# A change to a kernel

A Trainium2 kernel in raw Bass. Each change is traced through the code before it is run; then its result is given, and at the end why.

## The inputs

The reference program's inputs, by name, type and shape:

~~~text
x: float32 [32, 32, 256]
ctx_1024: float32 [32, 257, 256]
mask_1x1xSxS2_ik1: int32 [1, 1, 32, 257]
L0_xattn_wq: float32 [256, 256]
L0_xattn_bq: float32 [256]
L0_xattn_wk: float32 [256, 256]
L0_xattn_bk: float32 [256]
L0_xattn_wv: float32 [256, 256]
L0_xattn_bv: float32 [256]
L0_xattn_wo: float32 [256, 256]
L0_xattn_bo: float32 [256]
L0_attn_Wq: float32 [256, 256]
L0_attn_Wk: float32 [256, 256]
L0_attn_Wv: float32 [256, 256]
L0_attn_norm_w: float32 [8, 32]
L0_attn_Wo: float32 [256, 256]
L0_attn_bo: float32 [256]
L0_attn_diff_weight: float32 []
L0_ffn_router_w: float32 [8, 256]
L0_ffn_gate_w: float32 [8, 256, 512]
L0_ffn_gate_b: float32 [8, 512]
L0_ffn_up_w: float32 [8, 256, 512]
L0_ffn_up_b: float32 [8, 512]
L0_ffn_down_w: float32 [8, 512, 256]
L0_ffn_down_b: float32 [8, 256]
~~~

## The kernel

This version passes the check below. Parts that the changes do not touch are left out, as marked.

~~~python
from contextlib import ExitStack
import concourse.bass as bass
from concourse import mybir
ALU = mybir.AluOpType
ACT = mybir.ActivationFunctionType
AX = mybir.AxisListType
F32 = mybir.dt.float32
I32 = mybir.dt.int32
U32 = mybir.dt.uint32
P = 128
D = 256
DC = D // P
B = 32
S = 32
K = 257
KM = 256
KT = KM // P
H = 16
HD = D // H
GH = P // S
G = H // GH
HH = H // DC
T = B * S // P
BT = P // S
E = 8
F = 512
FT = F // P
TOK = B * S
TOPK = 2
# ... lines 30 to 37 stand in the diff
NCH = TOK // 512
MASKED = 10000.0
BIG = 3.0e38
# ... lines 41 to 47 stand in the diff
    def __call__(self, ins):
        self.n += 1
        ins.then_inc(self.sem, 1)
        self.eng.wait_ge(self.sem, self.base + self.n)
def tile_loop(eng, steps, per_tile, body):
# ... lines 53 to 63 stand in the diff
                      v_tail_d, expert_x, slots, out):
    with ExitStack() as ctx:
        def sb(name, shape, dt=F32):
            return ctx.enter_context(nc.sbuf_tensor(name, shape, dt))
        def sem(name):
            return ctx.enter_context(nc.semaphore(name))
        bank = [ctx.enter_context(nc.psum_tensor(f"bank{i}", [P, 512], F32)) for i in range(8)]
# ... lines 71 to 76 left out
        neg_half = sb("neg_half", [P, T])
# ... lines 78 to 80 left out
        sq, sk, sv, so = (sb(n, [P, DC, D]) for n in ("sq", "sk", "sv", "so"))
        wr = sb("wr", [P, DC, E])
        cols = sb("cols", [P, 4, DC])
# ... lines 84 to 87 left out
        one_m_dw = sb("one_m_dw", [P, 1])
# ... lines 89 to 93 left out
        mask_i = sb("mask_i", [P, K], I32)
        masked = sb("masked", [P, K])
# ... lines 96 to 122 left out
        at = [0]
        def piece(n):
            at[0] += n
            assert at[0] <= work.shape[1], at[0]
            return work[:, at[0] - n:at[0]]
        s_m = [piece(K) for g in range(G)]
# ... lines 129 to 141 stand in the diff
        q_flat = qT[:, :, :].rearrange("p c n -> p (c n)")
        bias_b = [q_flat[:, i * 2 * F:(i + 1) * 2 * F].rearrange("p (f n k) -> p n f k", f=FT, n=2)
# ... lines 144 to 156 left out
        o_sum = sb("o_sum", [P, DC, P])
        oT = sb("oT", [P, DC, P])
        x1 = sb("x1", [P, D])
        x1b = sb("x1b", [P, D])
        x1b_last = sb("x1b_last", [P, D])
        stats = sb("stats", [P, 6])
        mv = sb("mv", [P, 2])
        rstd = sb("rstd", [P, 1])
        xn1 = sb("xn1", [P, D])
        xn1T = sb("xn1T", [P, DC, P])
        qk1 = sb("qk1", [P, 2, DC, P])
# ... lines 168 to 176 left out
        o1T = sb("o1T", [P, DC, P])
        o1_sq = sb("o1_sq", [P, DC, P])
        ms = sb("ms", [P, 1])
        rms = sb("rms", [P, 1])
# ... lines 181 to 184 left out
        xn2 = sb("xn2", [P, D])
# ... lines 186 to 193 left out
        chosen_sum = sb("chosen_sum", [P, E])
# ... lines 195 to 204 left out
        before = sb("before", [P, P])
        ones_sq = sb("ones_sq", [P, P])
# ... lines 207 to 211 left out
        slot_f = sb("slot_f", [P, TOPK])
        slot_u = sb("slot_u", [P, TOPK], U32)
# ... lines 214 to 219 stand in the diff
        block_no = sb("block_no", [P, NB])
        count_i = sb("count_i", [P, E], I32)
# ... lines 222 to 227 left out
        whole = sb("whole", [P, E])
        early = sb("early", [P, E])
        done = sb("done", [P, E])
        base = sb("base", [P, E])
# ... lines 232 to 238 left out
        small_in, wq_in, wk_in, wv_in, wo_in, self_in, tail_in = (
            sem(n) for n in ("small_in", "wq_in", "wk_in", "wv_in", "wo_in", "self_in", "tail_in"))
        x_in = [sem(f"x_in{i}") for i in range(2)]
# ... lines 242 to 250 stand in the diff
        rows_in = [sem(f"rows_in{i}") for i in range(2)]
        bias_in = [sem(f"bias_in{i}") for i in range(2)]
        pool_steps, dve_steps, act_steps = sem("pool_steps"), sem("dve_steps"), sem("act_steps")
# ... lines 254 to 258 left out
        k_ps, k_evac, v_ps, v_evac, batch_ready = (
            sem(n) for n in ("k_ps", "k_evac", "v_ps", "v_evac", "batch_ready"))
        s_ps, s_masked, exp_done, inv_ready = (sem(n) for n in ("s_ps", "s_masked", "exp_done", "inv_ready"))
        bias_ps, bias_ready = sem("bias_ps"), sem("bias_ready")
        head_dims_ready = sem("head_dims_ready")
        pT_ps, pT0_evac, pT1_evac, o_ps, o_evac = (
            sem(n) for n in ("pT_ps", "pT0_evac", "pT1_evac", "o_ps", "o_evac"))
        spread_ready, spread_ps, oT_ready = (sem(n) for n in ("spread_ready", "spread_ps", "oT_ready"))
        y_ps, var1_ready, rstd1_ready, xn1_ready, x1T_ps, x1T_evac = (
            sem(n) for n in ("y_ps", "var1_ready", "rstd1_ready", "xn1_ready", "x1T_ps", "x1T_evac"))
        qk1_ps, qk1_evac, q1_bd_ready, v1_ps, v1_evac, s1_ps = (
            sem(n) for n in ("qk1_ps", "qk1_evac", "q1_bd_ready", "v1_ps", "v1_evac", "s1_ps"))
        s1_ready, exp1_done, attT_ready, o1_ps, o1_evac, y1_ps, ms_ready, rms_ready = (
            sem(n) for n in ("s1_ready", "exp1_done", "attT_ready", "o1_ps", "o1_evac", "y1_ps", "ms_ready", "rms_ready"))
        var2_ready, rstd2_ready, xn2_ready, x2T_ps, x2T_evac, lg_ps, lg_evac = (
            sem(n) for n in ("var2_ready", "rstd2_ready", "xn2_ready", "x2T_ps", "x2T_evac", "lg_ps", "lg_evac"))
        lg_centred, lg_exp, chosen_ready, gates_ready, rank_ps, gT_ready, slots_ready, seed_ps, y0_ready = (
            sem(n) for n in ("lg_centred", "lg_exp", "chosen_ready", "gates_ready", "rank_ps", "gT_ready",
                             "slots_ready", "seed_ps", "y0_ready"))
        q1_bd_half_ready = sem("q1_bd_half_ready")
        p1_fac_ready, att_ready = sem("p1_fac_ready"), sem("att_ready")
        zeros_ready, count_ps, table_ready = (sem(n) for n in ("zeros_ready", "count_ps", "table_ready"))
        xgT_ps, xgT_evac, gate_ps, gate_ready, up_ps, up_ready = (
            sem(n) for n in ("xgT_ps", "xgT_evac", "gate_ps", "gate_ready", "up_ps", "up_ready"))
# ... lines 283 to 285 left out
        def settle(eng):
            eng.nop(nofuse=True)
# ... lines 288 to 291 left out
        def _(sp):
# ... lines 293 to 322 left out
            def load_expert(e, part, signal):
                at_e = (E - 1 - e) * EW + part * DC * F
                src, n = ((gate_w, DC), (up_w, DC), (down_w, FT))[part]
                sp.dma_start(arena[:, bass.ds(at_e, DC * F)].rearrange("p (c f) -> p c f", c=n),
                             src.rearrange("e (c p) f -> p e c f", p=P)[:, bass.ds(e, 1), :, :].squeeze(1)
                             ).then_inc(signal, 16)
            def store_xn2(t, signal):
                sp.wait_ge(xn2_ready, t + 1)
                sp.dma_start(expert_x[bass.ds(t * P, P), :], xn2[:, :]).then_inc(signal, 16)
            def store_y0(t, signal):
                sp.wait_ge(y0_ready, t + 1)
                sp.dma_start(out[bass.ds(t * P, P), :], y0[:, :]).then_inc(signal, 16)
# ... lines 335 to 344 left out
            def load_ids(n):
                if n >= 3:
                    sp.wait_ge(xgT_ps, n - 2)
                row = sp.value_load(table[0:1, 2, n:n + 1], min_val=0, max_val=SLOTS - P)
                sp.dma_start(ids_i[:, n, :], slots[bass.ds(row, P), :]).then_inc(ids_in[n % 3], 16)
# ... lines 350 to 367 left out
            with sp.Fori(3, 7) as s:
                body(s)
                for part in range(3):
# ... lines 371 to 410 stand in the diff
        @block.gpsimd
        def _(pool):
# ... lines 413 to 452 left out
            def prepare_ahead(t, j):
                b = t * BT + j
                if not (isinstance(b, int) and b == 0):
                    pool.wait_ge(s_ps, 4 * b)
                prepare(b + BT - 1, (j - 1) % BT)
# ... lines 458 to 485 left out
            def close_att(t):
                pool.wait_ge(p1_fac_ready, t - 1)
                step(g.tensor_tensor(s1[:, :, :], s1[:, :, :],
                                     p1_fac[:, :].unsqueeze(2).to_broadcast([P, H, S]), ALU.mult))
                p1_v = s1[:, :, :].rearrange("p (h i) k -> p h i k", i=2)
# ... lines 491 to 499 stand in the diff
                step(g.tensor_scalar(rstd2[:, :], mv2[:, 1:2], LN_EPS, None, ALU.add))
                g.tensor_tensor(rstd2[:, :], rstd2[:, :], neg_half[:, 0:1], ALU.pow).then_inc(rstd2_ready, 1)
            def close_slots(t, signal):
                pool.wait_ge(slots_ready, t - 1)
# ... lines 504 to 529 left out
            def body(t, cross, attend, close):
# ... lines 531 to 534 left out
                if close:
# ... lines 536 to 542 stand in the diff
                if attend:
                    attend_rstd(t)
# ... lines 545 to 593 stand in the diff
        @block.tensor
        def _(pe):
            step = Steps(pe, None)
            mm = nc.tensor.matmul
            def first(t, n=0):
# ... lines 599 to 697 left out
            def weigh(t, j):
# ... lines 699 to 712 left out
                ins.then_inc(o_ps, 1)
# ... lines 714 to 727 stand in the diff
                if n in NSTAGE:
                    pe.wait_ge(table_ready, NSTAGE.index(n) + 2)
                return pe.value_load(table[0:1, 1, n:n + 1], min_val=0, max_val=(E - 1) * EW)
            def block_gate(n, w):
# ... lines 732 to 738 left out
            def block_up(n, w):
                if n >= 1:
                    pe.wait_ge(up_ready, n)
                for c in range(DC):
                    ins = mm(bank[1][:, :], xgT[:, c, :], arena[:, bass.ds(w + (DC + c) * F, F)],
                             start=(c == 0), stop=(c == DC - 1))
                ins.then_inc(up_ps, 1)
# ... lines 746 to 760 left out
            def close_weigh(t):
# ... lines 762 to 770 left out
                             attT_bd[:, h, :, :].rearrange("p b q -> p (b q)"), start=True, stop=True)
# ... lines 772 to 780 stand in the diff
            def turn_rows(to, rows, ready, count, done):
                pe.wait_ge(ready, count)
                for c in range(DC):
                    ins = nc.tensor.transpose(to[:, c * P:(c + 1) * P], rows[:, c * P:(c + 1) * P], ident[:, :])
                ins.then_inc(done, 1)
            def close_route(t):
                aside = place(t)
                pe.wait_ge(x2T_evac, t - 1)
                for c in range(DC):
                    ins = mm(aside[:, 0:E], xn2T[:, c, :], wr[:, c, :], start=(c == 0), stop=(c == DC - 1))
                ins.then_inc(lg_ps, 1)
# ... lines 792 to 800 left out
            def close_seed(t):
                aside = place(t)
                pe.wait_ge(gT_ready, t - 1)
                mm(aside[:, 0:D], gatesT[:, :], bd_r[:, :], start=True, stop=True).then_inc(seed_ps, 1)
# ... lines 805 to 818 left out
            def attend_qk(t):
                if first(t, 1):
                    pe.wait_ge(self_in, 16 * 8)
                pe.wait_ge(x1T_evac, t)
                for n, w in enumerate((sq, sk)):
                    for oc in range(DC):
                        for c in range(DC):
# ... lines 826 to 831 stand in the diff
                    ins = mm(misc[:, 0:D], xn1T[:, c, :], sv[:, c, :], start=(c == 0), stop=(c == DC - 1))
                ins.then_inc(v1_ps, 1)
            def attend_scores(t):
                pe.wait_ge(v1_evac, t)
# ... lines 836 to 841 stand in the diff
                                 q1_bd[:, c, b, :, :].rearrange("p h q -> p (h q)"), start=True, stop=True)
                ins.then_inc(s1_ps, 1)
            def body(t, cross, attend, close):
                for j in range(BT):
# ... lines 846 to 856 left out
                    if j == 1 and close:
# ... lines 858 to 863 stand in the diff
                        turn_rows(place(t), xn2, xn2_ready, t - 1, x2T_ps)
# ... lines 865 to 873 left out
                    if j == 2 and attend:
# ... lines 875 to 954 stand in the diff
        @block.scalar
        def _(act):
# ... lines 957 to 965 left out
# ... lines 966 to 976 stand in the diff
                a.copy(hT, bank[3][:, :].rearrange("p (f k) -> p f k", f=FT)).then_inc(hT_evac, 1)
            def halves_of(bk):
                return bk[:, 0:D].rearrange("p (c k) -> p c k", c=DC)
# ... lines 980 to 982 left out
            def close_lg_exp(t):
                act.wait_ge(lg_centred, t - 1)
                a.activation(lg_e[:, :], lg_c[:, :], ACT.Exp, accum_out=lg_sum[:, :]).then_inc(lg_exp, 1)
            def close_x2T(t, aside):
                act.wait_ge(x2T_ps, t - 1)
                a.copy(xn2T[:, :, :], halves_of(aside)).then_inc(x2T_evac, 1)
            def close_o1(t, aside):
                act.wait_ge(o1_ps, t - 1)
                a.copy(o1T[:, :, :], halves_of(aside)).then_inc(o1_evac, 1)
                a.activation(o1_sq[:, :, :], halves_of(aside), ACT.Square).then_inc(o1_evac, 1)
            def attend_x1T(t):
                act.wait_ge(x1T_ps, t)
                a.copy(xn1T[:, :, :], halves_of(bank[7])).then_inc(x1T_evac, 1)
            def attend_qk(t):
# ... lines 997 to 1002 stand in the diff
            def attend_exp(t):
                act.wait_ge(s1_ready, t)
                a.activation(s1[:, :, :], s1[:, :, :], ACT.Exp).then_inc(exp1_done, 1)
            def body(t, cross, attend, close):
                for j in range(BT):
# ... lines 1008 to 1023 left out
                    for g in range(G):
                        act.wait_ge(s_masked, 4 * b + g + 1)
                        if g == 0 and not (isinstance(b, int) and b < 2):
                            act.wait_ge(spread_ready, b - 1)
                        a.activation(p_exp[i][:, g, :], s_m[g][:, :], ACT.Exp, bias=s_min[:, g:g + 1], scale=-1.0,
                                     accum_out=p_sum[i][:, g:g + 1]).then_inc(exp_done, 1)
                        if g == 1 and j == 2 and close:
# ... lines 1031 to 1037 stand in the diff
                        if g == 3 and j == 2 and attend:
# ... lines 1039 to 1068 stand in the diff
                block_turned(n)
        @block.vector
        def _(dve):
# ... lines 1072 to 1130 left out
            def prepare_self():
# ... lines 1132 to 1135 left out
                dve.wait_ge(self_in, 16 * 8)
# ... lines 1137 to 1143 stand in the diff
                dve.wait_ge(s_ps, 4 * b + g + 1)
                if not (isinstance(b, int) and b == 0):
                    dve.wait_ge(exp_done, 4 * (b - 1) + g + 1)
# ... lines 1147 to 1150 left out
            def invert_sums(b, i):
                dve.wait_ge(exp_done, 4 * b)
# ... lines 1153 to 1166 stand in the diff
                settle(dve)
                w.bn_aggr(m[:, :], st[:, :]).then_inc(ready, 1)
            def make_table(first, after):
# ... lines 1170 to 1186 left out
                w.tensor_scalar(table[:, 1, first:after], b_expert[:, 0:blocks], float(-EW), float((E - 1) * EW),
# ... lines 1188 to 1203 stand in the diff
                    step(w.tensor_tensor(done[:, :], done[:, :], early[:, :], ALU.add))
            def block_gate(n):
                dve.wait_ge(gate_ps, n + 1)
# ... lines 1207 to 1217 stand in the diff
            def block_hidden(n):
                dve.wait_ge(up_ready, n + 1)
                dve.wait_ge(silu_done, n + 1)
                if n >= 1:
                    dve.wait_ge(hT_ps, n)
                w.tensor_tensor(h_rows, u_rows, silu, ALU.mult).then_inc(h_ready, 1)
            def block_weigh(n):
                dve.wait_ge(down_ps, n + 1)
                dve.wait_ge(ids_in[n % 3], 16 * (n // 3 + 1))
                if n >= 2:
                    dve.wait_ge(rows_added, 16 * (n - 1))
                w.tensor_scalar(y_rows[n % 2], bank[4][:, 0:D], ids[:, n, 1:2], None, ALU.mult).then_inc(y_ready, 1)
# ... lines 1230 to 1237 left out
            def close_turn(t):
                dve.wait_ge(att_ready, t - 1)
                for q in range(BT):
                    ins = w.transpose(attT_bd[32 * q:32 * q + 32, :, q, :], att[32 * q:32 * q + 32, :, :])
                ins.then_inc(attT_ready, 1)
            def close_ms(t, aside):
                dve.wait_ge(y1_ps, t - 1)
                w.tensor_scalar(ms[:, :], aside[:, D:D + 1], 1.0 / D, RMS_EPS, ALU.mult, ALU.add).then_inc(ms_ready, 1)
# ... lines 1246 to 1281 left out
            def close_rank(t, aside):
                dve.wait_ge(rank_ps, t - 1)
                step(w.tensor_tensor(pos[:, :], aside[:, 0:E], region[:, :], ALU.add))
                w.tensor_copy(gatesT[:, :], aside[0:E, P:2 * P]).then_inc(gT_ready, 1)
# ... lines 1286 to 1302 left out
            def close_y0(t, aside):
# ... lines 1304 to 1306 left out
                elif not (isinstance(t, int) and t <= 2):
                    dve.wait_ge(y0_stored, 16 * (t - 2))
                w.tensor_tensor(y0[:, :], aside[:, 0:D], x2[:, :], ALU.add).then_inc(y0_ready, 1)
            def attend_x1(t, x1b):
# ... lines 1311 to 1318 stand in the diff
                                ).then_inc(xn1_ready, 1)
            def attend_softmax(t):
# ... lines 1321 to 1326 left out
            def turn1(b):
                dve.wait_ge(pT_ps, 2 * b)
                w.tensor_copy(pT[1][:, :, :], bank[5][:, :].rearrange("p (k n) -> p k n", k=KT)).then_inc(pT1_evac, 1)
# ... lines 1330 to 1335 left out
            def body(t, cross, attend, close):
                aside = bank[1]
                for j in range(BT):
# ... lines 1339 to 1343 left out
                    if j == 0 and close:
# ... lines 1345 to 1350 stand in the diff
                    mask_scores(t, j, 1)
# ... lines 1352 to 1357 left out
                    if j == 3 and close:
# ... lines 1359 to 1450 stand in the diff
                block_hidden(n)
# ... lines 1452 to 1460 left out
    ins = {
        "x": a["x"].reshape(TOK, D),
        "ctxT": ctx.transpose(2, 0, 1),
        "ctx_tailT": ctx[:, KM, :].T,
        "mask": a["mask_1x1xSxS2_ik1"].reshape(S, K),
        "wqT": a["L0_xattn_wq"].T, "wkT": a["L0_xattn_wk"].T, "wvT": a["L0_xattn_wv"].T,
# ... lines 1467 to 1492 left out
~~~

## The check

Each version is built for the chip and then run in the instruction-level simulator with its race detector on. The run must end, and the outputs must be finite and agree with the reference within bounds. A version can fail by a data race, a semaphore race, a deadlock, NaN or inf, wrong values, a read of memory that it has not written, or a refusal by the build. The simulator fills memory that was never written with NaN and refuses most reads of bytes that still belong to an earlier tile. The race detector takes semaphore waits and drains, with what follows from them, as order. Queue order serves between TensorE's matmuls and transposes, except in the row-tile case below; on another engine it does not order a compute instruction's write after an earlier compute instruction's read, whatever the distance. It also counts as data races, when nothing orders them, two engines on one PSUM bank and 32-partition quadrant, reads included; two matmuls from different row tiles of one tiling mode into one bank and quadrant; and two Pool instructions in which different Q7 cores both read or both write the same 16 partitions, the cores being counted from each operand's start partition. A wait on an engine's compute instruction covers its earlier compute instructions. Most reads of SBUF or PSUM bytes last written under another tensor's name are refused, padding included.

## Change 1, to the kernel above

~~~diff
--- before.py
+++ after.py
@@ -30,8 +30,8 @@
 REGION = TOK
 NB = (TOK * TOPK + E * (P - 1)) // P
 TA = T - 2
-NSTAGE = [-(-(TOPK * P * t - E * (P - 1)) // P) for t in (TA, TA + 1)] + [NB]
-assert NSTAGE == [5, 7, 23]
+NSTAGE = [-(-(TOPK * P * t - E * (P - 1)) // P) for t in (TA - 1, TA, TA + 1)] + [NB]
+assert NSTAGE == [3, 5, 7, 23]
 SLOTS = (E - 1) * REGION + max(REGION, NB * P)
 EW = (2 * DC * F + FT * D)
 LATE = 1
@@ -41,7 +41,7 @@
 LN_EPS = 1e-5
 RMS_EPS = 1.1920928955078125e-07
 QSCALE = HD ** -0.5
-POOL_STEPS, DVE_STEPS = 4, 27
+POOL_STEPS, DVE_STEPS = 3, 27
 class Steps:
     def __init__(self, eng, sem):
         self.eng, self.sem, self.n, self.base = eng, sem, 0, 0
@@ -53,11 +53,14 @@
     body(0, True, False, False)
     body(1, True, True, False)
     before = steps.n
-    with eng.Fori(2, T) as t:
+    with eng.Fori(2, T - 1) as t:
         steps.base, steps.n = (t - 2) * per_tile + before, 0
         body(t, True, True, True)
         assert steps.n == per_tile, (steps.sem, steps.n)
-    steps.base, steps.n = 0, before + (T - 2) * per_tile
+    steps.base, steps.n = 0, before + (T - 3) * per_tile
+    body(T - 1, True, True, True)
+def is_last(t):
+    return isinstance(t, int) and t == T - 1
 def perceiver_program(nc, x, ctxT, ctx_tailT, mask, wqT, wkT, wvT, columns, woT, bo,
                       sqT, skT, svT, soT, sbo, diff_weight,
                       routerT, gate_w, gate_b, up_w, up_b, down_w, down_b, empty_slots,
@@ -129,13 +132,16 @@
         p_exp = [piece(G * K).rearrange("p (g k) -> p g k", g=G) for j in range(2)]
         pT = [piece(KT * 2 * P).rearrange("p (k n) -> p k n", k=KT) for c in range(DC)]
         at[0] = 0
-        xg = [piece(D) for _ in range(2)]
-        xgT = piece(D).rearrange("p (c k) -> p c k", c=DC)
-        y_rows = [piece(D) for _ in range(2)]
+        xg = [masked[:, 0:D], mask_i[:, 0:D].bitcast(F32)]
         g_rows = piece(F)
+        at[0] = 2 * K
+        h_rows = piece(F)
+        at[0] = G * K
         u_rows = piece(F)
         silu = piece(F)
-        h_rows = piece(F)
+        at[0] = 2 * G * K
+        y_rows = [piece(D) for _ in range(2)]
+        at[0] = 3 * G * K
         hT = piece(F).rearrange("p (f k) -> p f k", f=FT)
         x_all = sb("x_all", [P, T, D])
         qT = sb("qT", [P, DC, TOK + P])
@@ -214,6 +220,7 @@
         entry = sb("entry", [P, TOPK, 2])
         entry_i = entry[:, :, :].bitcast(I32)
         zeros = sb("zeros", [P, D])
+        xgT = zeros[:, :].rearrange("p (c k) -> p c k", c=DC)
         y0 = sb("y0", [P, D])
         up_to = sb("up_to", [P, E, E])
         block_i = sb("block_i", [P, NB], I32)
@@ -242,9 +249,11 @@
         cols_in, ones_ready = sem("cols_in"), sem("ones_ready")
         mask_in = sem("mask_in")
         ctx_in = [sem(f"ctx_in{j}") for j in range(BT)]
-        experts_in, late_in, empty_in, pads_in, xn2_stored, y0_stored, slots_stored, bias_stored, rows_added = (
-            sem(n) for n in ("experts_in", "late_in", "empty_in", "pads_in", "xn2_stored", "y0_stored",
+        experts_in, empty_in, pads_in, xn2_stored, y0_stored, slots_stored, bias_stored, rows_added = (
+            sem(n) for n in ("experts_in", "empty_in", "pads_in", "xn2_stored", "y0_stored",
                              "slots_stored", "bias_stored", "rows_added"))
+        late_in = [sem(f"late_in{i}") for i in range(3)]
+        k1_ps, k1_evac, count_taken = sem("k1_ps"), sem("k1_evac"), sem("count_taken")
         last_xn2_stored, last_y0_stored, last_slots_stored = (
             sem(n) for n in ("last_xn2_stored", "last_y0_stored", "last_slots_stored"))
         ids_in = [sem(f"ids_in{i}") for i in range(3)]
@@ -371,40 +380,43 @@
                     load_expert(s, part, experts_in)
             body(7)
             sp.wait_ge(v_ps, B - 2)
-            load_expert(E - 1, 0, late_in)
+            load_expert(E - 1, 0, late_in[0])
             store_xn2(TA - 1, xn2_stored)
-            sp.wait_ge(v_ps, B)
-            load_expert(E - 1, 1, late_in)
-            sp.wait_ge(s_ps, 4 * (B - 1))
-            load_expert(E - 1, 2, late_in)
-            store_y0(TA - 1, y0_stored)
             sp.wait_ge(bias_stored, 16 * BT)
-            sp.wait_ge(batch_ready, B + BT - 1)
-            sp.wait_ge(slots_stored, 16 * TOPK * TA)
+            sp.wait_ge(batch_ready, B)
+            sp.wait_ge(slots_stored, 16 * TOPK * (TA - 1))
             sp.wait_ge(table_ready, 1)
             load_ids(0)
             load_bias(0)
             load_ids(1)
             load_bias(1)
             load_ids(2)
-            store_xn2(TA, last_xn2_stored)
+            sp.wait_ge(v_ps, B)
+            load_expert(E - 1, 1, late_in[1])
+            sp.wait_ge(s_ps, 4 * (B - 1))
+            load_expert(E - 1, 2, late_in[2])
+            store_y0(TA - 1, y0_stored)
+            load_bias(2)
+            sp.wait_ge(slots_stored, 16 * TOPK * TA)
+            sp.wait_ge(table_ready, 2)
             load_ids(3)
-            load_bias(2)
             load_ids(4)
             load_bias(3)
+            store_xn2(TA, last_xn2_stored)
             load_bias(4)
-            store_xn2(TA + 1, last_xn2_stored)
             store_y0(TA, last_y0_stored)
             sp.wait_ge(last_slots_stored, 16 * TOPK)
-            sp.wait_ge(table_ready, 2)
-            for n in range(NSTAGE[0], NSTAGE[1]):
+            sp.wait_ge(table_ready, 3)
+            load_ids(5)
+            load_ids(6)
+            load_bias(5)
+            store_xn2(TA + 1, last_xn2_stored)
+            load_bias(6)
+            sp.wait_ge(last_slots_stored, 16 * TOPK * 2)
+            sp.wait_ge(table_ready, 4)
+            for n in range(NSTAGE[2], NB):
                 load_ids(n)
-                load_bias(n)
-            sp.wait_ge(last_slots_stored, 16 * TOPK * 2)
-            sp.wait_ge(table_ready, 3)
-            for n in range(NSTAGE[1], NB):
-                load_ids(n)
-                if n == NSTAGE[1]:
+                if n == NSTAGE[2]:
                     store_y0(TA + 1, last_y0_stored)
                 load_bias(n)
             sp.wait_ge(rows_added, 16 * NB)
@@ -491,9 +503,7 @@
                 g.tensor_tensor(att[:, :, :], p1_v[:, :, 0, :], p1_v[:, :, 1, :], ALU.add).then_inc(att_ready, 1)
             def close_rms(t):
                 pool.wait_ge(ms_ready, t - 1)
-                step(g.tensor_tensor(rms[:, :], ms[:, :], neg_half[:, 0:1], ALU.pow))
-                settle(pool)
-                g.tensor_scalar(rms[:, :], rms[:, :], one_m_dw[:, 0:1], None, ALU.mult).then_inc(rms_ready, 1)
+                g.tensor_tensor(rms[:, :], ms[:, :], neg_half[:, 0:1], ALU.pow).then_inc(rms_ready, 1)
             def close_rstd(t):
                 pool.wait_ge(var2_ready, t - 1)
                 settle(pool)
@@ -536,7 +546,8 @@
                     close_att(t)
                 if cross:
                     spread_batch(t, 0)
-                    prepare_ahead(t, 1)
+                    if not is_last(t):
+                        prepare_ahead(t, 1)
                 if close:
                     close_rms(t)
                     close_rstd(t)
@@ -545,49 +556,58 @@
                 if cross:
                     add_bias(t)
                     spread_batch(t, 1)
-                    prepare_ahead(t, 2)
+                    if not is_last(t):
+                        prepare_ahead(t, 2)
                 if attend:
                     attend_queries(t, DC)
+                if is_last(t):
+                    pool.wait_ge(pads_in, 32 * (1 + T - TA))
+                    pool.wait_ge(xn2_stored, 16 * (TA - 1))
+                    gather(0)
+                    gather(1)
                 if cross:
                     spread_batch(t, 2)
-                    prepare_ahead(t, 3)
-                if close:
+                    if not is_last(t):
+                        prepare_ahead(t, 3)
+                if close and not is_last(t):
                     close_slots(t, slots_stored)
             pool.wait_ge(empty_in, 16)
             tile_loop(pool, step, POOL_STEPS, body)
+            gather(2)
             spread_batch(T - 1, BT - 1)
             close_att(T)
-            pool.wait_ge(pads_in, 32 * (1 + T - TA))
-            pool.wait_ge(xn2_stored, 16 * TA)
+            close_slots(T - 1, slots_stored)
             attend_rstd(T)
             close_rms(T)
-            gather(0)
+            pool.wait_ge(xn2_stored, 16 * TA)
+            gather(3)
+            gather(4)
             close_rstd(T)
-            gather(1)
-            pool.wait_ge(y0_stored, 16 * TA)
+            pool.wait_ge(y0_stored, 16 * (TA - 1))
+            add(0)
             attend_queries(T, 1)
-            gather(2)
-            gather(3)
+            add(1)
             close_att(T + 1)
-            add(0)
             close_slots(T, last_slots_stored)
-            gather(4)
             close_rms(T + 1)
+            add(2)
             close_rstd(T + 1)
-            add(1)
             pool.wait_ge(last_xn2_stored, 16)
             gather(5)
             gather(6)
-            add(2)
-            close_slots(T + 1, last_slots_stored)
+            pool.wait_ge(y0_stored, 16 * TA)
             add(3)
             add(4)
+            close_slots(T + 1, last_slots_stored)
             pool.wait_ge(last_xn2_stored, 32)
             gather(7)
+            gather(8)
+            pool.wait_ge(last_y0_stored, 16)
+            add(5)
+            gather(9)
+            add(6)
             pool.wait_ge(last_y0_stored, 32)
-            add(5)
-            gather(8)
-            for n in range(6, NB):
+            for n in range(7, NB):
                 if n + 3 < NB:
                     gather(n + 3)
                 add(n)
@@ -714,14 +734,15 @@
             misc = bank[7]
             def place(t):
                 return {T: bank[2], T + 1: bank[7]}.get(t, bank[1]) if isinstance(t, int) else bank[1]
-            def count_choices(to):
-                mm(to[:, 0:E], ones_sq[:, :], chosen_sum[:, :], start=True, stop=True).then_inc(count_ps, 1)
+            def count_choices():
+                mm(bank[6][:, D:D + E], ones_sq[:, :], chosen_sum[:, :], start=True, stop=True).then_inc(count_ps, 1)
             def block_rows(n):
                 pe.wait_ge(rows_in[n % 2], 16 * (n // 2 + 1))
                 if n >= 1:
                     pe.wait_ge(xgT_evac, n)
+                to = bank[5] if n else bank[0]
                 for c in range(DC):
-                    ins = nc.tensor.transpose(bank[5][:, c * P:(c + 1) * P], xg[n % 2][:, c * P:(c + 1) * P],
+                    ins = nc.tensor.transpose(to[:, c * P:(c + 1) * P], xg[n % 2][:, c * P:(c + 1) * P],
                                               ident[:, :])
                 ins.then_inc(xgT_ps, 1)
             def block_weights(n):
@@ -772,9 +793,10 @@
                 ins.then_inc(o1_ps, 1)
             def close_project(t):
                 aside = place(t)
-                pe.wait_ge(o1_evac, 2 * (t - 1))
+                pe.wait_ge(o1_evac, 2 * t - 3)
                 for c in range(DC):
                     mm(aside[:, 0:D], o1T[:, c, :], so[:, c, :], start=(c == 0), stop=(c == DC - 1))
+                pe.wait_ge(o1_evac, 2 * (t - 1))
                 for c in range(DC):
                     ins = mm(aside[:, D:D + 1], o1_sq[:, c, :], ones_col[:, :], start=(c == 0), stop=(c == DC - 1))
                 ins.then_inc(y1_ps, 1)
@@ -826,6 +848,13 @@
                             ins = mm(misc[:, (n * DC + oc) * P:(n * DC + oc + 1) * P],
                                      w[:, c, oc * P:(oc + 1) * P], xn1T[:, c, :], start=(c == 0), stop=(c == DC - 1))
                 ins.then_inc(qk1_ps, 1)
+            def attend_half(to, w, done):
+                pe.wait_ge(x1T_evac, T)
+                for oc in range(DC):
+                    for c in range(DC):
+                        ins = mm(to[:, oc * P:(oc + 1) * P], w[:, c, oc * P:(oc + 1) * P], xn1T[:, c, :],
+                                 start=(c == 0), stop=(c == DC - 1))
+                ins.then_inc(done, 1)
             def attend_v(t):
                 pe.wait_ge(qk1_evac, t)
                 for c in range(DC):
@@ -836,6 +865,7 @@
                 pe.wait_ge(q1_bd_ready, t)
                 if isinstance(t, int) and t == T:
                     pe.wait_ge(q1_bd_half_ready, 1)
+                    pe.wait_ge(k1_evac, 1)
                 for c in range(DC):
                     for b in range(BT):
                         ins = mm(misc[32 * b:32 * b + 32, c * 256:(c + 1) * 256], qk1[:, 1, c, b * S:(b + 1) * S],
@@ -858,6 +888,9 @@
                         close_project(t)
                     if j == 3 and close:
                         close_rank(t)
+                    if j == 3 and is_last(t):
+                        pe.wait_ge(k_evac, B)
+                        block_rows(0)
                     if j == 2 and attend:
                         turn_rows(misc, xn1, xn1_ready, t, x1T_ps)
                     if j == 2 and close:
@@ -875,80 +908,97 @@
                         attend_v(t)
                     if j == 0 and attend:
                         attend_spread(t)
+                    if j == 0 and is_last(t):
+                        pe.wait_ge(slots_ready, TA - 1)
+                        pe.wait_ge(o_evac, t * BT - 1)
+                        count_choices()
                     if has_prev:
                         weigh(pt, pj)
                     if j == 0 and close:
                         close_weigh(t)
-                    if j == 3 and close:
+                    if j == 3 and close and not is_last(t):
                         close_seed(t)
             tile_loop(pe, step, 0, body)
-            pe.wait_ge(slots_ready, TA)
-            pe.wait_ge(k_evac, B)
-            count_choices(bank[0])
             turn(T - 1, BT - 1, 0)
+            pe.wait_ge(table_ready, 1)
+            w = block_weights(0)
+            pe.wait_ge(experts_in, 48 * (E - LATE))
+            pe.wait_ge(late_in[0], 16)
+            block_gate(0, w)
+            close_seed(T - 1)
             turn(T - 1, BT - 1, 1)
+            pe.wait_ge(late_in[1], 16)
+            pe.wait_ge(y0_ready, TA)
+            block_up(0, w)
             weigh(T - 1, BT - 1)
             attend_spread(T)
+            pe.wait_ge(pT1_evac, B)
+            block_rows(1)
+            w_last, w = w, block_weights(1)
+            block_turn(0)
+            block_gate(1, w)
+            pe.wait_ge(slots_ready, TA)
+            pe.wait_ge(o_evac, B)
+            count_choices()
+            block_rows(2)
             attend_project(T)
             close_weigh(T)
+            block_up(1, w)
             close_project(T)
+            pe.wait_ge(late_in[2], 16)
+            block_down(0, w_last)
+            w_last, w = w, block_weights(2)
+            block_gate(2, w)
             turn_rows(misc, xn1, xn1_ready, T, x1T_ps)
-            attend_qk(T)
+            block_up(2, w)
+            attend_half(misc, sq, qk1_ps)
+            block_turn(1)
+            pe.wait_ge(count_taken, 2)
+            attend_half(bank[6], sk, k1_ps)
+            turn_rows(place(T), xn2, xn2_ready, T - 1, x2T_ps)
             attend_v(T)
-            pe.wait_ge(table_ready, 1)
-            w = block_weights(0)
-            turn_rows(place(T), xn2, xn2_ready, T - 1, x2T_ps)
-            block_rows(0)
-            pe.wait_ge(experts_in, 48 * (E - LATE))
-            pe.wait_ge(late_in, 48 * LATE)
-            block_gate(0, w)
+            block_rows(3)
             close_route(T)
-            block_up(0, w)
-            block_rows(1)
-            block_turn(0)
+            block_down(1, w_last)
             attend_scores(T)
+            w_last, w = w, block_weights(3)
+            block_rows(4)
+            block_gate(3, w)
+            block_turn(2)
+            block_up(3, w)
             close_rank(T)
-            w_last, w = w, block_weights(1)
-            block_gate(1, w)
-            block_up(1, w)
-            block_down(0, w_last)
-            block_rows(2)
-            block_turn(1)
+            block_down(2, w_last)
             close_seed(T)
-            pe.wait_ge(slots_ready, T - 1)
-            count_choices(bank[6])
-            w_last, w = w, block_weights(2)
-            close_weigh(T + 1)
-            block_gate(2, w)
-            close_project(T + 1)
-            block_up(2, w)
-            block_down(1, w_last)
-            block_rows(3)
-            block_turn(2)
-            w_last, w = w, block_weights(3)
-            turn_rows(place(T + 1), xn2, xn2_ready, T, x2T_ps)
-            block_gate(3, w)
-            close_route(T + 1)
-            block_up(3, w)
-            block_down(2, w_last)
-            block_rows(4)
-            block_turn(3)
             w_last, w = w, block_weights(4)
             block_gate(4, w)
+            pe.wait_ge(slots_ready, T - 1)
+            count_choices()
+            block_up(4, w)
+            close_weigh(T + 1)
+            close_project(T + 1)
+            block_turn(3)
+            block_down(3, w_last)
+            turn_rows(place(T + 1), xn2, xn2_ready, T, x2T_ps)
+            block_rows(5)
+            close_route(T + 1)
+            block_turn(4)
+            block_down(4, w)
+            w = block_weights(5)
             close_rank(T + 1)
-            block_up(4, w)
-            block_down(3, w_last)
+            block_gate(5, w)
+            pe.wait_ge(slots_ready, T)
+            count_choices()
+            block_up(5, w)
             close_seed(T + 1)
-            pe.wait_ge(slots_ready, T)
-            count_choices(bank[6])
-            block_rows(5)
-            block_turn(4)
-            for n in range(5, NB):
-                w_last, w = w, block_weights(n)
+            w_last, w = w, block_weights(6)
+            block_rows(6)
+            block_turn(5)
+            for n in range(6, NB):
                 block_gate(n, w)
                 block_up(n, w)
                 block_down(n - 1, w_last)
                 if n + 1 < NB:
+                    w_last, w = w, block_weights(n + 1)
                     block_rows(n + 1)
                 block_turn(n)
             block_down(NB - 1, w)
@@ -966,11 +1016,18 @@
             act.wait_ge(tails_evac, 1)
             def block_rows(n):
                 act.wait_ge(xgT_ps, n + 1)
-                a.copy(xgT, bank[5][:, 0:D].rearrange("p (c k) -> p c k", c=DC)).then_inc(xgT_evac, 1)
+                if n == 0:
+                    act.wait_ge(pads_in, 32 * (1 + T - TA))
+                else:
+                    act.wait_ge(up_ps, n)
+                a.copy(xgT, (bank[5] if n else bank[0])[:, 0:D].rearrange("p (c k) -> p c k", c=DC)
+                       ).then_inc(xgT_evac, 1)
             def block_silu(n):
                 act.wait_ge(gate_ready, n + 1)
                 if n >= 1:
                     act.wait_ge(h_ready, n)
+                else:
+                    act.wait_ge(spread_ready, B - 1)
                 a.activation(silu, g_rows, ACT.Silu).then_inc(silu_done, 1)
             def block_turned(n):
                 act.wait_ge(hT_ps, n + 1)
@@ -997,6 +1054,10 @@
                 act.wait_ge(qk1_ps, t)
                 a.activation(qk1[:, :, :, :], bank[7][:, :].rearrange("p (n c k) -> p n c k", n=2, c=DC),
                              ACT.Copy, scale=QSCALE ** 0.5).then_inc(qk1_evac, 1)
+            def attend_half(n, ready, signal):
+                act.wait_ge(ready, T if n == 0 else 1)
+                a.activation(qk1[:, n, :, :], halves_of(bank[6] if n else bank[7]), ACT.Copy, scale=QSCALE ** 0.5
+                             ).then_inc(signal, 1)
             def attend_v(t):
                 act.wait_ge(v1_ps, t)
                 a.copy(v1[:, :], bank[7][:, 0:D]).then_inc(v1_evac, 1)
@@ -1031,7 +1092,9 @@
                             close_x2T(t, bank[1])
                         if g == 1 and j == 2 and attend:
                             attend_qk(t)
-                        if g == 3 and j == 3 and attend:
+                        if g == 1 and j == 3 and is_last(t):
+                            block_rows(0)
+                        if g == 3 and j == 3 and attend and not is_last(t):
                             attend_exp(t)
                         if g == 1 and j == 0 and close:
                             close_o1(t, bank[1])
@@ -1039,30 +1102,39 @@
                             attend_v(t)
             tile_loop(act, Steps(act, act_steps), 0, body)
             turn0(B)
-            close_o1(T, bank[2])
-            attend_x1T(T)
-            attend_qk(T)
-            attend_v(T)
-            close_x2T(T, bank[2])
-            block_rows(0)
+            act.wait_ge(pT_ps, 2 * B)
+            a.copy(pT[1][:, :, :], bank[5][:, :].rearrange("p (k n) -> p k n", k=KT)).then_inc(pT1_evac, 1)
+            attend_exp(T - 1)
             block_silu(0)
-            close_lg_exp(T)
             block_rows(1)
             block_turned(0)
-            attend_exp(T)
+            close_o1(T, bank[2])
             block_silu(1)
             block_rows(2)
+            attend_x1T(T)
+            attend_half(0, qk1_ps, qk1_evac)
             block_turned(1)
-            close_o1(T + 1, bank[7])
+            attend_half(1, k1_ps, k1_evac)
+            close_x2T(T, bank[2])
+            attend_v(T)
             block_silu(2)
             block_rows(3)
+            close_lg_exp(T)
             block_turned(2)
-            close_x2T(T + 1, bank[7])
+            attend_exp(T)
             block_silu(3)
             block_rows(4)
+            close_o1(T + 1, bank[7])
             block_turned(3)
+            block_silu(4)
+            close_x2T(T + 1, bank[7])
+            block_rows(5)
+            block_turned(4)
             close_lg_exp(T + 1)
-            for n in range(4, NB):
+            block_silu(5)
+            block_rows(6)
+            block_turned(5)
+            for n in range(6, NB):
                 block_silu(n)
                 if n + 1 < NB:
                     block_rows(n + 1)
@@ -1137,7 +1209,8 @@
                 w.transpose(biasT[:, 0, :], bg_c[:, :, :].rearrange("p e f -> p (e f)"))
                 w.transpose(biasT[:, 1, :], bu_c[:, :, :].rearrange("p e f -> p (e f)")).then_inc(bias_turned, 1)
                 for c in range(DC):
-                    ins = w.tensor_scalar(so[:, c, :], so[:, c, :], cols[:, 3, c:c + 1], None, ALU.mult)
+                    ins = w.tensor_scalar(so[:, c, :], so[:, c, :], cols[:, 3, c:c + 1], one_m_dw[:, 0:1],
+                                          ALU.mult, ALU.mult)
                 step(ins)
             def mask_scores(t, j, g):
                 b = t * BT + j
@@ -1153,14 +1226,17 @@
                 if not (isinstance(b, int) and b <= 2):
                     dve.wait_ge(spread_ready, b - 2)
                 w.reciprocal(p_inv[i][:, :], p_sum[i][:, :]).then_inc(inv_ready, 1)
-            def finish_weighing(t):
+            def spread_halves():
+                return bank[7][:, :].rearrange("p (c n k) -> p c n k", c=DC, n=2)
+            def weigh_tail(t):
                 dve.wait_ge(spread_ps, t)
-                both = bank[7][:, :].rearrange("p (c n k) -> p c n k", c=DC, n=2)
                 tail = v_tail[:, :, bass.ds((t - 1) * BT, BT)].unsqueeze(3).to_broadcast([P, DC, BT, S])
                 step(w.tensor_tensor(o_sum[:, :, :].rearrange("p c (b q) -> p c b q", b=BT),
-                                     both[:, :, 1, :].rearrange("p c (b q) -> p c b q", b=BT), tail, ALU.mult))
+                                     spread_halves()[:, :, 1, :].rearrange("p c (b q) -> p c b q", b=BT), tail, ALU.mult))
+            def finish_weighing(t):
+                dve.wait_ge(o_evac, t * BT)
                 step(w.tensor_tensor(o_sum[:, :, :], o_sum[:, :, :], o_raw[:, :, :], ALU.add))
-                w.tensor_tensor(oT[:, :, :], o_sum[:, :, :], both[:, :, 0, :], ALU.mult).then_inc(oT_ready, 1)
+                w.tensor_tensor(oT[:, :, :], o_sum[:, :, :], spread_halves()[:, :, 0, :], ALU.mult).then_inc(oT_ready, 1)
             def norm_stats(x_ap, st, m, ready):
                 settle(dve)
                 step(w.bn_stats(st[:, :], x_ap))
@@ -1188,16 +1264,20 @@
                                 ALU.mult, ALU.add)
                 w.tensor_scalar(table[:, 2, first:after], b_first[:, 0:blocks], float(P), None, ALU.mult
                                 ).then_inc(table_ready, 1)
-            def stage_table(s):
-                first, after = (0, *NSTAGE)[s:s + 2]
+            def read_count(s):
                 whole = s < len(NSTAGE) - 1
                 dve.wait_ge(count_ps, s + 1)
-                step(w.tensor_scalar(count_i[:, :], bank[6 if s else 0][:, 0:E], float(0 if whole else P - 1), None, ALU.add))
+                w.tensor_scalar(count_i[:, :], bank[6][:, D:D + E], float(0 if whole else P - 1), None, ALU.add
+                                ).then_inc(count_taken, 1)
+            def count_blocks(s):
+                dve.wait_ge(count_taken, s + 1)
                 step(w.tensor_scalar(nblocks_i[:, :], count_i[:, :], P.bit_length() - 1, None, ALU.logical_shift_right))
                 step(w.tensor_copy(nblocks[:, :], nblocks_i[:, :]))
                 step(w.tensor_tensor(nblocks[:, :], nblocks[:, :], done[:, :], ALU.subtract))
+            def stage_table(s):
+                first, after = (0, *NSTAGE)[s:s + 2]
                 make_table(first, after)
-                if whole:
+                if s < len(NSTAGE) - 1:
                     step(w.tensor_tensor(early[:, :], nblocks[:, :], ends[:, :], ALU.subtract))
                     step(w.tensor_scalar(early[:, :], early[:, :], float(after - first), 0.0, ALU.add, ALU.max))
                     step(w.tensor_tensor(early[:, :], early[:, :], nblocks[:, :], ALU.min))
@@ -1207,11 +1287,15 @@
                 dve.wait_ge(bias_in[n % 2], 16 * (n // 2 + 1))
                 if n >= 1:
                     dve.wait_ge(silu_done, n)
+                else:
+                    dve.wait_ge(exp_done, 4 * (B - 1) + 2)
                 w.tensor_tensor(g_rows.rearrange("p (f k) -> p f k", f=FT),
                                 bank[0][:, :].rearrange("p (f k) -> p f k", f=FT), bias_b[n % 2][:, 0, :, :], ALU.add
                                 ).then_inc(gate_ready, 1)
             def block_up(n):
                 dve.wait_ge(up_ps, n + 1)
+                if n == 0:
+                    dve.wait_ge(spread_ready, B - 1)
                 w.tensor_tensor(u_rows.rearrange("p (f k) -> p f k", f=FT),
                                 bank[1][:, :].rearrange("p (f k) -> p f k", f=FT), bias_b[n % 2][:, 1, :, :], ALU.add
                                 ).then_inc(up_ready, 1)
@@ -1311,8 +1395,8 @@
                 dve.wait_ge(y_ps, t)
                 dve.wait_ge(xb_ready, t)
                 step(w.tensor_tensor(x1[:, :], bank[7][:, 0:D], x_all[:, bass.ds(t - 1, 1), :].squeeze(1), ALU.add))
+                norm_stats(x1[:, :], stats, mv, var1_ready)
                 w.tensor_tensor(x1b[:, :], x1[:, :], sbo_s[:, :], ALU.add)
-                norm_stats(x1[:, :], stats, mv, var1_ready)
             def attend_xn1(t):
                 dve.wait_ge(rstd1_ready, t)
                 w.tensor_scalar(xn1[:, :], x1[:, :], mv[:, 0:1], rstd[:, 0:1], ALU.subtract, ALU.mult
@@ -1345,6 +1429,8 @@
                         close_sums(t)
                     if j == 3 and close:
                         close_gates(t)
+                    if j == 1 and is_last(t):
+                        count_blocks(0)
                     if j == 1 and isinstance(t, int) and t == 0:
                         prepare_self()
                     mask_scores(t, j, 0)
@@ -1359,92 +1445,104 @@
                         close_rank(t, aside)
                     mask_scores(t, j, 2)
                     mask_scores(t, j, 3)
-                    if j == 3 and close:
+                    if j == 3 and close and not is_last(t):
                         close_slots(t)
                     if j == 1 and close:
                         close_x2(t, aside, x1b)
                     if j == 1 and attend:
                         attend_x1(t, x1b)
-                    if j == 3 and close:
+                    if j == 3 and close and not is_last(t):
                         close_y0(t, aside)
                     if j == 3 and attend:
                         attend_softmax(t)
                     if j == 2 and close:
                         close_lg(t, aside)
+                    if j == 0 and is_last(t):
+                        dve.wait_ge(o_ps, b)
+                        read_count(0)
                     if has_prev:
                         pick_heads(b, pj)
                     if j == 0 and attend:
-                        dve.wait_ge(o_evac, t * BT)
+                        weigh_tail(t)
                         finish_weighing(t)
                     if j == 1 and attend:
                         attend_xn1(t)
                     if j == 1 and close:
                         close_xn2(t)
+                    if j == 1 and is_last(t):
+                        stage_table(0)
                     if j == 2 and close:
                         close_top(t)
             tile_loop(dve, step, DVE_STEPS, body)
             invert_sums(B, 1)
-            turn1(B)
+            close_y0(T - 1, bank[1])
             close_sums(T)
+            block_gate(0)
+            close_slots(T - 1)
+            block_up(0)
             pick_heads(B, BT - 1)
-            dve.wait_ge(o_evac, B)
+            block_hidden(0)
+            weigh_tail(T)
+            close_turn(T)
             finish_weighing(T)
-            close_turn(T)
+            read_count(1)
+            count_blocks(1)
+            block_gate(1)
+            stage_table(1)
             attend_x1(T, x1b_last)
-            stage_table(0)
+            block_up(1)
+            close_ms(T, bank[2])
             attend_xn1(T)
-            close_ms(T, bank[2])
+            block_hidden(1)
+            block_weigh(0)
             close_x2(T, bank[2], x1b)
+            block_gate(2)
+            close_xn2(T)
+            block_up(2)
+            block_hidden(2)
             dve.wait_ge(qk1_evac, T)
             w.tensor_tensor(
                 q1_bd[:, 1, :, :, :],
                 qk1[:, 0, 1, :].rearrange("p (b q) -> p b q", b=BT).unsqueeze(2).to_broadcast([P, BT, HH, S]),
                 head_mask[:, :].unsqueeze(1).unsqueeze(3).to_broadcast([P, BT, HH, S]), ALU.mult
                 ).then_inc(q1_bd_half_ready, 1)
-            close_xn2(T)
-            block_gate(0)
             close_lg(T, bank[2])
             close_top(T)
-            block_up(0)
-            block_hidden(0)
+            block_weigh(1)
+            attend_softmax(T)
             close_gates(T)
-            attend_softmax(T)
-            block_gate(1)
+            block_gate(3)
             close_sums(T + 1)
-            block_up(1)
-            block_hidden(1)
+            close_rank(T, bank[2])
+            block_up(3)
+            close_slots(T)
+            close_y0(T, bank[2])
             close_turn(T + 1)
-            block_weigh(0)
-            close_rank(T, bank[2])
-            close_slots(T)
-            block_gate(2)
-            close_y0(T, bank[2])
+            read_count(2)
+            count_blocks(2)
+            stage_table(2)
             close_ms(T + 1, bank[7])
+            block_weigh(2)
+            block_hidden(3)
             close_x2(T + 1, bank[7], x1b_last)
-            block_up(2)
-            block_hidden(2)
-            block_weigh(1)
+            block_gate(4)
+            block_up(4)
             close_xn2(T + 1)
-            stage_table(1)
-            block_gate(3)
-            block_up(3)
-            block_hidden(3)
+            block_hidden(4)
+            block_weigh(3)
             close_lg(T + 1, bank[7])
             close_top(T + 1)
             close_gates(T + 1)
-            block_weigh(2)
-            block_gate(4)
+            block_weigh(4)
             close_rank(T + 1, bank[7])
             close_slots(T + 1)
-            block_up(4)
-            block_hidden(4)
-            block_weigh(3)
-            stage_table(2)
             block_gate(5)
+            read_count(3)
+            count_blocks(3)
+            stage_table(3)
+            block_up(5)
             close_y0(T + 1, bank[7])
-            block_up(5)
             block_hidden(5)
-            block_weigh(4)
             for n in range(6, NB):
                 block_gate(n)
                 block_up(n)
~~~

### Trace

1. Hunks in order:
   - `NSTAGE` becomes [3, 5, 7, 23]; `POOL_STEPS` goes from 4 to 3.
   - `tile_loop` runs Fori(2, 7) and then a static body(7).
   - `xg` moves to `masked` and `mask_i`, `xgT` to `zeros`. `h_rows`, `u_rows`, `silu`, `y_rows` and `hT` get new offsets in `work`.
   - `late_in` splits in three; `k1_ps`, `k1_evac` and `count_taken` are new.
   - SP loads ids and bias earlier. Pool folds `one_m_dw` out of `close_rms` and gathers blocks 0 and 1 inside the last tile.
   - PE counts into bank[6][:, D:D+E], turns block 0 through bank[0], and its tail is reordered. ACT and DVE tails follow, `turn1` of the last batch moves to ACT, and `so` takes two scalars.

2. Stage sizes. (256·5 − 1016)/128 = 2.06 gives 3 and (1536 − 1016)/128 = 4.06 gives 5; then 7 and 23. `block_weights` waits for `NSTAGE.index(n) + 2`: n=3 needs table 2, n=5 needs 3, n=7 needs 4. Four `stage_table` calls exist, so each wait is reachable.

3. Step counts. `close_rms` loses one `step`, so 3 closes. On DVE, `x1b` moves without a step, and `weigh_tail` plus `finish_weighing` keep the two old ones. 27 stands. After the Fori, `steps.n = before + 5 * per_tile` matches t = 2..6.

4. First count. At t=7, j=0, PE waits `slots_ready` 5 and `o_evac` 27, then writes bank 6 columns 256 to 263, and `weigh` of batch 27 follows. DVE waits `o_ps` 28 before `read_count(0)`. Does the next weigh collide with that read? It needs `pick_heads`, issued after the read on the same in-order engine. `chosen_sum` next changes in `close_slots(T - 1)`, in the tail. The bank is also safe in the tail: `count_taken` 2 precedes `attend_half(bank[6], ...)`, and `k1_evac` precedes the third count.

5. `work` offsets, K=257, G=4:
   - s_m is 0..1028, p_exp[0] 1028..2056, p_exp[1] 2056..3084, pT[0] 3084..3596.
   - `g_rows` 0..512 needs s_m[0] and s_m[1] read: `exp_done` 4·31+2 = 126 closes it. `h_rows` 514..1026 follows `silu_done`, after all the exps on ACT.
   - `u_rows` and `silu`, 1028..2052, wait `spread_ready` 31, and `up_ps` or ACT's `turn0(B)` covers the PE turns of batch 30.
   - `y_rows` and `hT` are written after PE's last weigh. All of these are views of one tensor, so the name rule is met.

6. `xgT` on `zeros`. The pad stores read `zeros`; ACT waits `pads_in` 96 before the first write. Later copies wait `up_ps` n, so gate and up of block n−1 have read it. PE reads the same tensor name. Closed.

7. `xg` on `masked` and `mask_i`. `gather(0)` and `gather(1)` sit before `spread_batch(t, 2)` of tile 7. Printed conditions are `pads_in`, `xn2_stored` 80 and, through the ids load, `table_ready` 1 from DVE at j=1. `mask_scores` for batches 30 and 31 may run later. Does it read either mask tensor? Its body lines and `gather` are left out, so neither the read nor a further wait is visible. The suspicion stays open: a data race if `masked` is the tensor read per batch, nothing if it is a set-up intermediate. Both slices are 256 of 257 columns, and the bitcast keeps 4 bytes.

8. Can the last tile lock? SP before `load_ids(0)`: `xn2_ready` 6 comes from DVE at j=1, `batch_ready` 32 from the kept preparations, `slots_stored` 160 from Pool at t=6, `table_ready` 1 from j=1. None needs the gather. PE's `block_rows(0)` at j=3 waits for rows_in[0], and Pool reaches it after `attend_queries`, fed by ACT's `attend_qk` at j=2. No cycle.

9. Tail start. PE `block_gate(0)` needs xgT_evac 1 and late_in[0]. `close_seed(T-1)` writes bank 1, DVE `close_y0` raises `y0_ready` to 6, and `block_up(0)` waits exactly that. late_in[1] is issued after `v_ps` 32, before any SP wait on block 0. ACT copies pT[1] after `pT_ps` 64, then runs `attend_exp(T-1)`, which `close_sums(T)` needs. PE reaches turn 1 without needing `close_sums`. The `pT1_evac` change of producer is ordered through `pT_ps`.

10. Tail middle. DVE `read_count(1)` is served after gate 1 and the turn of block 0; gate 1 needs ACT rows 1, released by `up_ps` 1. `gather(3)` needs table 2 from `stage_table(1)`, already done before `attend_x1`. ACT's `block_silu(2)` comes after `close_x2T(T)`; DVE issues `close_xn2(T)` before `block_hidden(2)`, so it resolves. `block_weigh(2)` needs `rows_added` 16 from `add(0)`, whose y0 wait is 80.

11. Tail end. The third count follows PE gate 4, with gate_ready 4 from DVE before `read_count(2)`. `close_turn(T+1)` needs Pool's `close_att(T+1)`, which follows `add(1)` and y_ready 2. `block_weigh(4)` needs rows_added 48 from `add(2)`; `add(4)` needs it in turn and sits later. `gather(9)` needs xgT_ps 8 from PE's trip n=6, where `block_down(5)` needs y_ready 5 only. Closed.

12. Weight registers. down(0..3) get `w_last` of the same block, down(4) gets `w` before weights(5), and the loop enters with w_last=5, w=6. Trip 22 calls down(21), and down(22) follows after the loop.

13. `so` scaling. Both pointer scalars are fp32, so they share one dtype, as the Trainium skill's VectorE page requires, and a common factor 1−dw commutes with the projection. The square sum does not use `so`, so values hold. The writer of `one_m_dw` and any wait before `prepare_self` are left out.

14. `x1b` now follows `bn_aggr`. `close_x2` of the same j read the old x1b earlier, and the steps inside `attend_x1` order the overwrite after it. `close_project` reads only `o1T` at 2t−3, the first increment of `close_o1`, and `o1_sq` after 2(t−1).

15. Weighing. Every printed counter, bank and offset closes. The riskiest new access is the gather into `masked` during tile 7; no printed line shows a reader of it after the set-up, and none proves its absence. If the forecast fails, it most likely fails as a data race there. The forecast is a pass with real doubt.

Verdict before the run: it passes the check (chance of passing: 60 in 100).

### Result

The version failed with a data race.

~~~text
PsumBankConflict: PSUM bank conflict (core 0): PE WRITE(bank2) and the earlier Activation READ(bank2) both use PSUM bank 2, partitions 0-31, and nothing orders them: the earlier instruction is Activation instruction #356 and engine PE is only synchronized with Activation instructions through #355.
Prior Instruction I-5116 : ACT Activation out=[dt.float32@o1_sq_set:[[256, 128], [1, 256]]] in=[dt.float32@bank2_set:[[512, 128], [1, 256]], 0, 1, 0] func=ActivationFunctionType.Square  update:S[o1_evac]++1
Current Instruction I-2906 :  PE Matmult wait:S[o1_evac]>=13 out=[dt.float32@bank2_set:[[512, 128], [1, 256]]] in=[dt.float32@so_set:[[512, 128], [1, 256]], dt.float32@o1T_set:[[256, 128], [1, 128]]] start_tensor_calc=True stop_tensor_calc=False tile_size=(128, 128) tile_position=(0, 0) 
~~~

## Trying a fix

The message puts a PE matmul into bank2, released by `o1_evac`>=13, against ACT's earlier Square read of bank2 (#356); PE is synchronized only through #355. `close_o1(T, bank[2])` first copies to `o1T` and then squares into `o1_sq`, both from the bank that `place(T)` gives. With T = 8, `2 * t - 3` is 13, the copy's increment; the Square raises 14, which PE awaits only after the `so` matmuls. Disjoint columns do not help, since the conflict is per bank and quadrant. The change's split wait in `close_project` set it off. All matmuls there must follow increment `2 * (t - 1)`, so the full wait belongs in front. That one place also cures bank[1] in the loop and bank[7] for T + 1; moving only the tail call would not.

~~~diff
--- before.py
+++ after.py
@@ -794,8 +794,7 @@
             def close_project(t):
                 aside = place(t)
-                pe.wait_ge(o1_evac, 2 * t - 3)
+                pe.wait_ge(o1_evac, 2 * (t - 1))
                 for c in range(DC):
                     mm(aside[:, 0:D], o1T[:, c, :], so[:, c, :], start=(c == 0), stop=(c == DC - 1))
-                pe.wait_ge(o1_evac, 2 * (t - 1))
                 for c in range(DC):
                     ins = mm(aside[:, D:D + 1], o1_sq[:, c, :], ones_col[:, :], start=(c == 0), stop=(c == DC - 1))
~~~

For T the wait becomes 14, so the Square has finished before PE writes bank2; for T + 1 it becomes 16 and covers bank7. ACT issues both increments back to back with no wait between them, so no new lock arises, and no count or space total moves. The remaining risk is a later fault in the reordered tail that this one hid, including left-out waits in `gather` and `block_gate`. A pass is more likely than not. Chance of passing: 77 in 100.

The patched version passed the check.

The run confirms that waiting for both increments of `close_o1` before any matmul of `close_project` passes the check; the patched version was not run on a chip. The patch cures the fault. It gives up one part of the change: the `so` matmuls can no longer start while the Square still runs. "cures bank[1] in the loop" claims more than was shown: the message names bank 2 alone, and whether bank 1 was open in the loop rests on left-out lines. For bank 7 the printed code bears the try out: the wait for 15 left the Square of `close_o1(T + 1, bank[7])` uncovered, and the wait for 16 covers it.

## Why change 1 failed

The deciding rule is stated by the check and by the Trainium skill's PSUM page: two engines must not use one bank and quadrant at once, reads included. Before the change, one wait for both increments stood ahead of either matmul group and covered both of ACT's reads of the bank. In the loop, likely another wait of PE on ACT orders the same accesses on bank 1, but those lines are left out. A run on a chip would be harmed if the accesses overlap: the page reports `PSUM_COLLISION` and mostly wrong data for the reader.

The trace in hindsight. Step 14 went wrong. It noted that "`close_project` reads only `o1T` at 2t−3" and stopped at operands read, never asking what the matmuls write. The printed `aside[:, 0:D]` as their output, set beside `halves_of(aside)` in both lines of `close_o1`, would have shown a second reader that the lower count leaves out. Step 15's claim that every printed bank closes fails with it.

Step 7 left a possible race on `masked` and `mask_i` open, and step 15 named it the riskiest place. The patch does not touch those gathers and the patched version passed, so the check finds no fault there.

To carry over. When a wait before a matmul is lowered to an earlier increment of the same producer, check the bank that the matmul writes as well as the operands it reads: every earlier read or write of that bank and quadrant by another engine must be ordered before the matmul, by the lower count or by another wait.
